# A change to a kernel

A Trainium2 kernel in raw Bass. Each change is traced through the code before it is run; then its result is given, and at the end why.

## The inputs

From the reference program:

~~~python
kernel_name = 'mk_xattn_ffn_d2_seqx_r8_37a8e2'
~~~

The reference program's inputs, by name, type and shape:

~~~text
x: float32 [16, 56, 256]
ctx_1024: float32 [16, 1500, 128]
L0_xattn_Wq: float32 [256, 256]
L0_xattn_bq: float32 [256]
L0_xattn_Wk: float32 [128, 256]
L0_xattn_bk: float32 [256]
L0_xattn_Wv: float32 [128, 256]
L0_xattn_bv: float32 [256]
L0_xattn_Wkv_dca: float32 [128, 512]
L0_xattn_bkv_dca: float32 [512]
L0_xattn_qn_w: float32 [16]
L0_xattn_qn_b: float32 [16]
L0_xattn_kn_w: float32 [16]
L0_xattn_kn_b: float32 [16]
L0_xattn_kn_dca_w: float32 [16]
L0_xattn_kn_dca_b: float32 [16]
L0_xattn_Wo: float32 [256, 256]
L0_xattn_bo: float32 [256]
L0_ffn_input_ids: int32 [4, 128]
L0_ffn_gate_w: float32 [16, 256]
L0_ffn_gate_b: float32 [16]
L0_ffn_W1: float32 [16, 176, 256]
L0_ffn_W3: float32 [16, 176, 256]
L0_ffn_W2: float32 [16, 256, 176]
L0_ffn_Ws1: float32 [176, 256]
L0_ffn_Ws3: float32 [176, 256]
L0_ffn_Ws2: float32 [256, 176]
L1_xattn_Wq: float32 [256, 2048]
L1_xattn_Wk: float32 [128, 2048]
L1_xattn_Wv: float32 [128, 2048]
L1_xattn_Wo: float32 [2048, 256]
L1_xattn_gq: float32 [128]
L1_xattn_gk: float32 [128]
L1_ffn_w_gate: float32 [832, 256]
L1_ffn_w_up: float32 [832, 256]
L1_ffn_w_down: float32 [256, 832]
~~~

## The kernel

This version passes the check below. Parts that the changes do not touch are left out, as marked.

~~~python
from contextlib import ExitStack
import numpy as np
import concourse.bass as bass
from concourse import mybir
F32 = mybir.dt.float32
BF16 = mybir.dt.bfloat16
F32R = mybir.dt.float32r
U32 = mybir.dt.uint32
ALU = mybir.AluOpType
ACT = mybir.ActivationFunctionType
X = mybir.AxisListType.X
P = 128
B, NQ, D = 16, 56, 256
C, H = 128, 16
HQ = H * NQ
HALF = HQ // 2
SEQ, DCA = 1500, 16
NK = 12
# ... lines 19 to 30 left out
RING = 4
# ... lines 32 to 36 left out
def first_splits(nc, g, ctx):
    sb = lambda n, s, d=F32: ctx.enter_context(nc.sbuf_tensor(f"n_{n}", s, d))
    N = lambda n: g.sem(f"n_{n}")
# ... lines 40 to 56 left out
def split_context(pool, g):
    pool.wait_ge(g.yT_in[0], 16)
    pool.tensor_tensor(g.yh[0][:, :], g.yT[0][:, :], g.ones[:, 0:1].broadcast_to([P, SEQ]), ALU.mult).then_inc(g.y_high, 1)
# ... lines 60 to 64 left out
def split_first_weights(dve, g):
# ... lines 66 to 69 left out
    for n, (t, m) in enumerate(((g.kbias, g.bmean), (g.wkv, g.wmean))):
        dve.wait_ge(g.w0_steps, 1 + n)
        dve.scalar_tensor_tensor(out=by_head(t[:, 0:D]), in0=m[:, :, None].broadcast_to([P, H, HD0]),
# ... lines 73 to 81 left out
def phase_keys(nc, g):
    with ExitStack() as ctx:
        sb = lambda n, s, d=F32: ctx.enter_context(nc.sbuf_tensor(f"n_{n}", s, d))
        N = lambda n: g.sem(f"n_{n}")
# ... lines 86 to 100 left out
        scaled, rooted, inverted = N("scaled"), N("rooted"), N("inverted")
# ... lines 102 to 113 left out
        held = lambda b: not isinstance(b, int) or 0 <= b < B
        later = lambda n: not isinstance(n, int) or n > 0
# ... lines 116 to 125 left out
        def _(sp):
            sp.dma_start(g.xbuf[0:E * CAP, :], g.a["empty"]).then_inc(g.empty_out, 16)
            sp.dma_start(g.ypairs[0:2 * T, :], g.a["zeros"]).then_inc(g.empty_out, 16)
            def step(b, i, pair):
# ... lines 130 to 134 left out
                if not isinstance(b, int) or b < B - 2:
# ... lines 136 to 146 left out
        def _(pool):
            def high_y(b, i, pair):
# ... lines 149 to 152 left out
                pool.tensor_tensor(yh[i][:, :], yT[i][:, :], g.ones[:, 0:1].broadcast_to([P, SEQ]), ALU.mult)\
# ... lines 154 to 161 left out
            def step(b, i, pair):
                for j in range(NK):
# ... lines 164 to 175 left out
                    if held(c):
# ... lines 177 to 180 left out
                        pool.tensor_tensor(by_head(khat[0:n, k % KH, :])[:, :, 0:HD0 - 1],
                                           by_head(kb[0:n, k % KB, :])[:, :, 0:HD0 - 1],
                                           rs[0:n, k, :].unsqueeze(2).broadcast_to([n, H, HD0 - 1]), ALU.mult)\
                            .then_inc(k_hat, 1)
                    if not isinstance(b, int) or b < B - 1:
# ... lines 186 to 191 left out
        def _(pe):
            pe.wait_ge(w_split, 2)
            def step(b, i, pair):
                if held(b):
                    pe.wait_ge(y_split, b + 1)
                def squared_heads(j, s):
                    n, unit = rows1(j), 2 * (NK * b + j) + s
                    high, low = yh[i][:, j * P:j * P + n], yl[i][:, j * P:j * P + n]
                    if later(unit - 2):
                        pe.wait_ge(slot_free, unit - 2)
# ... lines 202 to 231 left out
        def _(act):
            def roots(b):
                act.wait_ge(scaled, b + 1)
                act.activation(g.rk[:, b, :, :], g.rk[:, b, :, :], ACT.Sqrt).then_inc(rooted, 1)
            def step(b, i, pair):
                for j in range(NK):
                    def squares(s):
                        n, unit = rows1(j), 2 * (NK * b + j) + s
                        act.wait_ge(prod, unit + 1)
                        if later(unit - 2):
                            act.wait_ge(sq_free, unit - 2)
# ... lines 243 to 251 left out
                    if held(b):
# ... lines 253 to 258 left out
                        if isinstance(b, int) and b == 0 and j == 0:
# ... lines 260 to 275 left out
        def _(dve):
            dve.memset(eps0[:, :], 1e-6).then_inc(set_up, 1)
            dve.memset(g.rk[:, :, NK - 1, :], 1.0).then_inc(set_up, 1)
            dve.memset(v1[1][:, :, :, :], 1.0).then_inc(set_up, 1)
            dve.wait_ge(set_up, 6)
            def scale(b):
                dve.wait_ge(sq_free, 2 * NK * (b + 1))
                dve.tensor_scalar(g.rk[:, b, :, :], g.rk[:, b, :, :], 1.0 / HD1, 1e-5, ALU.mult, ALU.add)\
                    .then_inc(scaled, 1)
            def invert(b, j):
                dve.reciprocal(g.rk[:, b, j:j + 3, :], g.rk[:, b, j:j + 3, :]).then_inc(inverted, 1)
            def step(b, i, pair):
                for j in range(NK):
                    def sums(s):
                        n, unit = rows1(j), 2 * (NK * b + j) + s
                        dve.wait_ge(slot_free, unit + 1)
                        dve.tensor_reduce(g.rk[0:n, b, j, 8 * s:8 * s + 8],
# ... lines 293 to 319 left out
def phase_layernorm(nc, g, name):
    with ExitStack() as ctx:
# ... lines 322 to 331 left out
        def _(dve):
# ... lines 333 to 347 left out
            for n in range(0, 4, 2):
                dve.wait_ge(tr, n + 1)
                dve.tensor_copy(g.xnT[:, 0, n // 2 * HALF:(n // 2 + 1) * HALF], ps[n][:, 0:HALF]).then_inc(copied, 1)
        @block.scalar
        def _(act):
# ... lines 353 to 355 left out
            for n in range(1, 4, 2):
                act.wait_ge(tr, n + 1)
                act.activation(g.xnT[:, 1, n // 2 * HALF:(n // 2 + 1) * HALF], ps[n][:, 0:HALF], ACT.Copy).then_inc(copied, 1)
# ... lines 359 to 367 left out
def phase_queries0(nc, g):
    with ExitStack() as ctx:
        sb = lambda n, s, d=F32: ctx.enter_context(nc.sbuf_tensor(f"q0_{n}", s, d))
        S = lambda n: g.sem(f"q0_{n}")
# ... lines 372 to 376 left out
        in_done = S("in_done")
        q_psum, q_ready, c_psum, c_ready, sq_ready = S("q_psum"), S("q_ready"), S("c_psum"), S("c_ready"), S("sq_ready")
        sum_psum, rooted, inverted = S("sum_psum"), S("rooted"), S("inverted")
        qn_ready, qs_ready = S("qn_ready"), S("qs_ready")
        eps_set, qw_ready, d_psum, high, split, stored = [
            S(n) for n in ("eps_set", "qw_ready", "d_psum", "high", "split", "stored")]
# ... lines 383 to 398 left out
        def _(pe):
            def both(dst, lhs, rhs):
                for n in range(2):
                    mm = pe.matmul(dst[:, n, 0:HALF], lhs, rhs[:, n * HALF:(n + 1) * HALF], start=True, stop=True)
                return mm
            pe.wait_ge(in_done, 48)
            for half in range(2):
                for n in range(2):
                    for k in range(2):
                        mm = pe.matmul(ps[half][:, n, 0:HALF], wqa[:, k, half * P:(half + 1) * P],
                                       g.xnT[:, k, n * HALF:(n + 1) * HALF], start=(k == 0), stop=(k == 1))
# ... lines 410 to 423 left out
        def _(act):
            for half in range(2):
                act.wait_ge(c_psum, half + 1)
                act.activation(v2(sq[half]), ps[2 + half][:, :, 0:HALF], ACT.Square).then_inc(sq_ready, 1)
            high_weights(act, g)
            act.wait_ge(eps_set, 1)
            for half in range(2):
                act.wait_ge(sum_psum, half + 1)
                act.activation(v2(rq[half]), ps[half][:, :, 0:HALF], ACT.Sqrt, scale=1.0 / HD0, bias=eps[:, 0:1])\
                   .then_inc(rooted, 1)
            for half in range(2):
                act.wait_ge(d_psum, half + 1)
                act.activation(v2n(half, 0), ps[2 + half][:, :, 0:HALF], ACT.Copy).then_inc(high, 1)
        @block.vector
        def _(dve):
            dve.memset(eps[:, :], 1e-6).then_inc(eps_set, 1)
            dve.wait_ge(in_done, 48)
            for half in range(2):
                dve.wait_ge(q_psum, half + 1)
                dve.tensor_scalar(v2(qa[half]), ps[half][:, :, 0:HALF], g.cols[:, half, 0:1], None, ALU.add)\
                   .then_inc(q_ready, 1)
            for half in range(2):
                dve.wait_ge(sq_ready, half + 1)
                dve.tensor_copy(v2(qc[half]), ps[2 + half][:, :, 0:HALF]).then_inc(c_ready, 1)
# ... lines 448 to 460 left out
            for half in range(2):
                dve.wait_ge(high, half + 1)
                dve.tensor_tensor(v2n(half, 1), ps[2 + half][:, :, 0:HALF], v2n(half, 0), ALU.subtract)\
                    .then_inc(split, 1)
            split_weights(dve, g)
def phase_dca(nc, g):
    NKD = B * DCA
    GB = 4
    with ExitStack() as ctx:
        sb = lambda n, s, d=F32: ctx.enter_context(nc.sbuf_tensor(f"d_{n}", s, d))
        S = lambda n: g.sem(f"d_{n}")
# ... lines 472 to 485 left out
        y_in, w_in, eps_set, rep_ready = S("y_in"), S("w_in"), S("eps_set"), S("rep_ready")
        k_psum, k_steps, v_var, rooted, kT_psum, kT_ready, km_ready = [
            S(n) for n in ("k_psum", "k_steps", "v_var", "rooted", "kT_psum", "kT_ready", "km_ready")]
        v_psum, v_ready, s_psum, s_max, s_ready, p_ready, p_sum, p_inv, pn_ready = [
            S(n) for n in ("v_psum", "v_ready", "s_psum", "s_max", "s_ready", "p_ready", "p_sum", "p_inv", "pn_ready")]
        pT_psum, pT_ready, o_psum, o_ready = [S(n) for n in ("pT_psum", "pT_ready", "o_psum", "o_ready")]
# ... lines 492 to 501 left out
        def _(pe):
# ... lines 503 to 524 left out
            def scores(n):
                if n >= 2:
                    pe.wait_ge(s_ready, n - 1)
                for k in range(GB):
                    b = GB * n + k
                    for half in range(2):
                        mm = pe.matmul(sc[n % 2][0:NQ, (2 * k + half) * P:(2 * k + half + 1) * P],
                                       g.qs[half][:, b * NQ:(b + 1) * NQ],
                                       km[:, half, b, :, :].rearrange("p h k -> p (h k)"), start=True, stop=True)
                mm.then_inc(s_psum, 1)
            scores(0)
            scores(1)
            for n in range(G):
# ... lines 538 to 548 left out
                if n + 2 < G:
                    scores(n + 2)
# ... lines 551 to 561 left out
        def _(act):
# ... lines 563 to 565 left out
            def exponentials(n):
                act.wait_ge(s_ready, n + 1)
# ... lines 568 to 581 left out
        def _(pool):
            pool.memset(eps[:, :], 1e-6).then_inc(eps_set, 1)
            pool.wait_ge(y_in, 16)
            pool.tensor_copy(yrep[:, :, :, :], ydT[:, :].rearrange("p (b k) -> p b k", b=B).unsqueeze(2)
                             .broadcast_to([P, B, 8, DCA])).then_inc(rep_ready, 1)
        @block.vector
        def _(dve):
            kh = kk[:, :, :].rearrange("p t (h d) -> p (t h) d", d=HD0)
            sh = ksq[:, :, :].rearrange("p t (h d) -> p (t h) d", d=HD0)
            wide = lambda col: col.unsqueeze(2).broadcast_to([P, 2 * H, HD0])
# ... lines 592 to 605 left out
            def masked_values(n):
                dve.wait_ge(v_psum, n + 1)
                dve.tensor_tensor(vm[:, 2 * n:2 * n + 2, :].rearrange("p b (a c) -> p (b a) c", a=2),
                                  pv[:, :].rearrange("p (a c) -> p a c", a=4),
                                  g.blk[:, :].unsqueeze(1).broadcast_to([P, 4, P]), ALU.mult).then_inc(v_ready, 1)
# ... lines 611 to 616 left out
            for half in range(2):
                dve.tensor_tensor(km[:, half, :, :, :],
                                  kT[:, half, :].rearrange("p (b k) -> p b k", b=B).unsqueeze(2).broadcast_to([P, B, 8, DCA]),
                                  g.hmask[:, :].unsqueeze(1).unsqueeze(3).broadcast_to([P, B, 8, DCA]), ALU.mult)\
                   .then_inc(km_ready, 1)
            p3 = lambda n: pr[n % 2][:, :, :, :].rearrange("p b h k -> p (b h) k")
            along = lambda col: col.unsqueeze(2).broadcast_to([NQ, GB * H, DCA])
            def shift(n):
# ... lines 625 to 630 left out
                dve.tensor_tensor(p3(n), s3, along(smax[n % 2][:, :]), ALU.subtract).then_inc(s_ready, 1)
# ... lines 632 to 653 left out
def split_wq(pool, g, c):
    w, high, low = g.wq[c % 2][:, :, :], g.wqh[c % 2][:, :, :], g.wql[c % 2][:, :, :]
    pool.wait_ge(g.wq_in[c % 2], 16 * (c // 2) + 16)
    pool.tensor_tensor(high, w, g.ones[:, 0:1].unsqueeze(1).broadcast_to([P, 2, HC * HD1]), ALU.mult).then_inc(g.wq_high, 1)
    pool.wait_ge(g.wq_high, c + 1)
    pool.tensor_tensor(low, w, high, ALU.subtract).then_inc(g.wq_split, 1)
def phase_queries1(nc, g):
# ... lines 661 to 664 left out
    with ExitStack() as ctx:
        sb = lambda n, s, d=F32: ctx.enter_context(nc.sbuf_tensor(f"q1_{n}", s, d))
        S = lambda n: g.sem(f"q1_{n}")
# ... lines 668 to 682 left out
        sc_in, wk_in, sc_ready = S("sc_in"), [S("wk_in0"), S("wk_in1")], S("sc_ready")
        x_high, x_split = S("x_high"), S("x_split")
        wk_scaled, wk_high, wk_split = S("wk_scaled"), S("wk_high"), S("wk_split")
        q_psum, squared, summed, rooted, inverted, q_normed = [
            S(n) for n in ("q_psum", "squared", "summed", "rooted", "inverted", "q_normed")]
        qT_psum, q_high, q_low = S("qT_psum"), S("q_high"), S("q_low")
        out_psum, copied, q0_high, q0_split = S("out_psum"), S("copied"), S("q0_high"), S("q0_split")
        lowered, dve_lowered = [S("lowered0"), S("lowered1")], S("dve_lowered")
        block = ctx.enter_context(nc.Block())
        v2 = lambda t, half: t[:, :, half * HALF:(half + 1) * HALF]
# ... lines 693 to 724 left out
        def _(pool):
# ... lines 726 to 729 left out
            def key_weights_of(c):
# ... lines 731 to 733 left out
                pool.tensor_tensor(wkh[c % 2][:, :, :], wk[c % 2][:, :, :], g.ones[:, 0:1].unsqueeze(1).broadcast_to([P, HC, C]),
# ... lines 735 to 757 left out
        def _(pe):
# ... lines 759 to 781 left out
            def back(v, c, h, half):
# ... lines 783 to 788 left out
                dst = po[v % 2][:, 0:HALF]
# ... lines 790 to 800 left out
        def _(act):
# ... lines 802 to 820 left out
            def out(v, c, h, half):
# ... lines 822 to 825 left out
                for t in (qo, qe):
                    act.activation(t[place[n]][:, 8 * half:8 * half + 8, side * NQ:(side + 1) * NQ],
                                   po[v % 2][:, 0:HALF].rearrange("p (b q) -> p b q", q=NQ), ACT.Copy).then_inc(copied, 1)
# ... lines 829 to 841 left out
        def _(dve):
# ... lines 843 to 851 left out
            def normalise(u):
                dve.wait_ge(rooted, u + 1)
                dve.reciprocal(ss[:, u % 4, :], ss[:, u % 4, :]).then_inc(inverted, 1)
                dve.wait_ge(inverted, u + 1)
                if u >= 4:
                    dve.wait_ge(qT_psum, u - 3)
                dve.tensor_tensor(by_head(qn[u % 4]), by_head(pq[u % 4][0:TT, :]),
                                  ss[:, u % 4, :].unsqueeze(2).broadcast_to([TT, HC, HD1]), ALU.mult).then_inc(q_normed, 1)
# ... lines 860 to 881 left out
            for u in range(UNITS + BACK):
                if 0 <= u - 1 < UNITS:
                    normalise(u - 1)
# ... lines 885 to 922 left out
def phase_attention1(nc, g):
    rows = lambda j: P if j < NK - 1 else KR1
    LAG = 5
    SC = 2 * NK
    USES = SC + 2
    SPREAD = 3
    SLOT = 2 * SPREAD + 2
    slot_of = lambda unit: unit + (2 if unit >= SLOT else 0)
# ... lines 931 to 936 left out
    ACT_HALF = range(2, NK, 2)
    od = g.odram
    with ExitStack() as ctx:
# ... lines 940 to 943 left out
        S = [g.S0, sb("S1", [P, NK, HQ])]
# ... lines 945 to 947 left out
        ring = [ctx.enter_context(nc.psum_tensor(f"a1_ring{i}", [P, 512], F32)) for i in range(RING)]
        tb = ctx.enter_context(nc.psum_tensor(f"a1_tb", [P, 512], F32))
        ob = [ctx.enter_context(nc.psum_tensor(f"a1_ob{i}", [P, 512], F32)) for i in range(3)]
        N = lambda n: g.sem(f"a1_{n}")
        one_set = N("one_set")
        s_ready, s_scaled, mx_ready = N("s_ready"), N("s_scaled"), N("mx_ready")
        mT_ready, mT_taken, diag_ready = N("mT_ready"), N("mT_taken"), N("diag_ready")
        mb_psum, mb_ready, shifted = N("mb_psum"), N("mb_ready"), N("shifted")
        p_ready, p_used = N("p_ready"), N("p_used")
        rden_ready, on_ready = N("rden_ready"), N("on_ready")
        oT_ready, oT_copied, stored = N("oT_ready"), N("oT_copied"), g.o_stored
        dve_shifted = N("dve_shifted")
        m_psum, m_copied, act_scaled = N("m_psum"), N("m_copied"), N("act_scaled")
        block = ctx.enter_context(nc.Block())
        from_ = lambda b, least: not isinstance(b, int) or b >= least
        by_act = lambda unit: sum(2 * j + 1 <= unit for j in ACT_HALF)
        def steps(step):
            step(0, 0, 0, True, True, False, False)
            step(1, 0, 1, True, True, True, False)
            yield
            step(B - 2, B // 2 - 1, 0, True, True, True, True)
            step(B - 1, B // 2 - 1, 1, True, False, True, True)
            step(B, B // 2, 0, False, False, True, True)
            step(B + 1, B // 2, 1, False, False, False, True)
        @block.sync
        def _(sp):
            def load_next(b, i):
                if from_(b, 2):
                    sp.wait_ge(s_ready, SC * (b - 1))
                load_split(sp, g, b, i)
                sp.dma_start(Qh[i][:, :].bitcast(F32), g.qhdram[b]).then_inc(ys_in[i], 16)
                sp.dma_start(Ql[i][:, :].bitcast(F32), g.qldram[b]).then_inc(ys_in[i], 16)
            def refill(b, i):
                sp.wait_ge(p_used, NK * (b - 1))
                load_rows(sp, g, b, i)
            for i in range(2):
                sp.wait_ge(g.q_stored[i], 16 * NG)
            load_next(1, 1)
            sp.dma_start(g.wv[:, :, :], g.a["L1_WvT"].rearrange("h d c -> d h c")).then_inc(g.wv_in, 16)
            sp.dma_start(g.M[:, :, :], g.a["L1_Wo"].rearrange("h d n -> d h n")).then_inc(g.wo_in, 16)
            load_next(2, 0)
            with sp.Fori(0, B // 2 - 2) as u:
                for i in range(2):
                    load_next(2 * u + 3 + i, 1 - i)
                    refill(2 * u + 2 + i, i)
            load_next(B - 1, 1)
            refill(B - 2, 0)
            refill(B - 1, 1)
            sp.wait_ge(p_used, NK * (B - 1))
            sp.wait_ge(stored, 16 * (B // 2))
            sp.dma_start(g.ot0, od[0:B // 2].rearrange("b c n -> c b n")).then_inc(g.ot0_in, 16)
        @block.tensor
        def _(pe):
            def step(b, pair, i, front, nxt, back, end):
                def scores(j):
                    n = rows(j)
                    if j == 0:
                        pe.wait_ge(ys_in[i], 64 * pair + (64 if i else 32))
                    first = isinstance(b, int) and b == 0
                    for half in range(2):
                        use = slot_of(2 * j + half)
                        r = (USES * i + use) % RING
                        if use < 4:
                            if from_(b, 1):
                                pe.wait_ge(s_scaled, SC * b - 3 + use)
                        elif use in (SLOT + 4, SLOT + 5):
                            if from_(b, 1):
                                pe.wait_ge(mb_ready, 2 * (b - 1) + use - SLOT - 3)
                        else:
                            unit = use - 4 if use < SLOT + 4 else use - 6
                            if first and unit % 2 and unit // 2 in ACT_HALF:
                                pe.wait_ge(act_scaled, 8 * (ACT_HALF.index(unit // 2) + 1))
                            else:
                                pe.wait_ge(s_scaled, SC * b + unit + 1 - (by_act(unit) if first else 0))
                        cols = slice(half * HALF, (half + 1) * HALF)
                        dst = ring[r][0:n, 0:HALF]
                        high, low = yh[i][:, j * P:j * P + n], yl[i][:, j * P:j * P + n]
                        pe.matmul(dst, high, Qh[i][:, cols], start=True, stop=False)
                        pe.matmul(dst, high, Ql[i][:, cols], start=False, stop=False)
                        mm = pe.matmul(dst, low, Qh[i][:, cols], start=False, stop=True)
                        mm.then_inc(s_ready, 1)
                def output(bb, j, k_):
                    n = rows(j)
                    pe.wait_ge(p_ready, NK * bb + j + 1)
                    for k, (lo, hi) in enumerate(OI):
                        for q in range(lo, hi):
                            mm = pe.matmul(ob[k][:, (q - lo) * (C + 1):(q - lo + 1) * (C + 1)],
                                           S[k_][0:n, j, q * P:(q + 1) * P], y1[k_][0:n, j, :],
                                           start=(j == 0 and q == lo), stop=(j == NK - 1),
                                           skip_group_check=True)
                    mm.then_inc(p_used, 1)
                def maxima(k):
                    if k:
                        pe.wait_ge(mT_taken, 2 * (b - 1) + 1)
                    else:
                        pe.wait_ge(mx_ready, NK * b)
                        if from_(b, 3):
                            pe.wait_ge(oT_copied, 2 * (b - 2))
                    lo, hi = TI[k]
                    for q in range(lo, hi):
                        mm = pe.transpose(tb[:, (q - lo) * P:(q - lo + 1) * P], mx[1 - i][:, q * P:(q + 1) * P], g.ident[:, :])
                    mm.then_inc(mT_ready, 1)
                def spread():
                    if isinstance(b, int) and b == 1:
                        pe.wait_ge(one_set, 3)
                    for half in range(2):
                        pe.wait_ge(diag_ready, FT * b - (0 if half else FT - TI[0][1]))
                        if front:
                            pe.wait_ge(s_scaled, SC * b + SLOT - 4 + half + 1)
                        pe.matmul(ring[(USES * i + SLOT + half) % RING][:, 0:HALF], ones[:, :],
                                  diag[:, half * HALF:(half + 1) * HALF], start=True, stop=True).then_inc(mb_psum, 1)
                def transposes_out(k):
                    lo, hi = TI[k]
                    pe.wait_ge(on_ready, 3 * (b - 1))
                    if k:
                        pe.wait_ge(oT_copied, 2 * (b - 2) + 1)
                    else:
                        pe.wait_ge(mT_taken, 2 * b if back else 2 * B)
                    for q in range(lo, hi):
                        mm = pe.transpose(tb[:, (q - lo) * P:(q - lo + 1) * P], on[:, q, :], g.ident[:, :])
                    mm.then_inc(oT_ready, 1)
                def weights(lo, hi):
                    for m in range(lo, hi):
                        if m == 0:
                            pe.wait_ge(g.wo_in, 16)
                            pe.wait_ge(g.wv_in, 16)
                        if m >= 3:
                            pe.wait_ge(m_copied, m - 2)
                        for k in range(2):
                            mm = pe.matmul(ob[m % 3][:, k * D:(k + 1) * D], g.wv[:, 2 * m + k, :], g.M[:, 2 * m + k, :],
# ... lines 1078 to 1085 stand in the diff
                        maxima(0)
                    if end and j < LAG:
                        for t in ((NK - LAG - 1 + j,) if j < LAG - 1 else (NK - 2, NK - 1)):
                            output(b - 2, t, i)
                    if back and j == 1:
                        maxima(1)
                    if back and j == SPREAD:
                        spread()
                    if back and j > LAG:
                        if j == LAG + 1:
                            pe.wait_ge(y1_in[1 - i], 32 * (pair + i))
                            if isinstance(b, int) and b == 1:
                                pe.wait_ge(m_copied, NM)
                            if from_(b, 2):
                                pe.wait_ge(on_ready, 3 * (b - 1))
                        output(b - 1, j - LAG - 1, 1 - i)
                    if end and j in (LAG + 1, LAG + 2):
                        transposes_out(j - LAG - 1)
            pe.wait_ge(one_set, 2)
            s = steps(step)
            next(s)
            with pe.Fori(0, B // 2 - 2) as u:
                for i in range(2):
                    step(2 * u + 2 + i, u + 1, i, True, True, True, True)
            for _ in s:
                pass
        @block.vector
        def _(dve):
            for i in range(2):
                dve.memset(y1[i][:, :, C:C + 1], 1.0).then_inc(one_set, 1)
            def shift(b, k, j, by):
                n = rows(j)
                dve.tensor_tensor(S[k][0:n, j, :], S[k][0:n, j, :], by[0:n, :], ALU.subtract).then_inc(dve_shifted, 1)
            def normalise(b):
                for k, (lo, hi) in enumerate(OI):
                    den = ob[k][:, 0:(hi - lo) * (C + 1)].rearrange("p (a n) -> p a n", n=C + 1)
                    ins = dve.reciprocal(rden[:, lo:hi], den[:, :, C])
                ins.then_inc(rden_ready, 1)
                dve.wait_ge(rden_ready, b - 1)
                for k, (lo, hi) in enumerate(OI):
                    den = ob[k][:, 0:(hi - lo) * (C + 1)].rearrange("p (a n) -> p a n", n=C + 1)
                    dve.tensor_tensor(on[:, lo:hi, :], den[:, :, 0:C],
                                      rden[:, lo:hi].unsqueeze(2).broadcast_to([P, hi - lo, C]), ALU.mult)\
                       .then_inc(on_ready, 1)
            def reduced(b, k):
                lo, hi = TI[k]
# ... lines 1132 to 1165 stand in the diff
                        if first:
                            for k in range(2):
                                dve.wait_ge(g.q_stored[k], 16 * NG)
                            dve.tensor_copy(ones[:, :], g.ones[:, :]).then_inc(one_set, 1)
                        dve.wait_ge(s_scaled, SC * b + 4)
                        dve.tensor_tensor(mx[i][:, :], S[i][:, 0, :], S[i][:, 1, :], ALU.max).then_inc(mx_ready, 2)
                    if back and j == 1:
                        reduced(b, 1)
                    if front and j >= 2:
                        dve.wait_ge(s_scaled, SC * b + 2 * j + 2 - (by_act(2 * j + 1) if first else 0))
                        if first and j in ACT_HALF:
                            dve.wait_ge(act_scaled, 8 * (ACT_HALF.index(j) + 1))
                        dve.wait_ge(mx_ready, NK * b + j)
                        dve.tensor_tensor(mx[i][0:n, :], mx[i][0:n, :], S[i][0:n, j, :], ALU.max).then_inc(mx_ready, 1)
                if first:
                    dve.sem_inc(s_scaled, len(ACT_HALF))
            s = steps(step)
            next(s)
            with dve.Fori(0, B // 2 - 2) as u:
                for i in range(2):
                    step(2 * u + 2 + i, u + 1, i, True, True, True, True)
            for _ in s:
                pass
        @block.gpsimd
        def _(pool):
            def step(b, pair, i, front, nxt, back, end):
                last = isinstance(b, int) and b == B
                for j in range(NK):
                    n = rows(j)
                    if back and not (last and j in DVE_LAST) and not (isinstance(b, int) and b == B - 1 and j in DVE_END):
                        if j == 0 or last and j == 1:
                            pool.wait_ge(mb_ready, 2 * b)
                        pool.tensor_tensor(S[1 - i][0:n, j, :], S[1 - i][0:n, j, :], (mb2 if last else mb)[0:n, :], ALU.subtract)\
                            .then_inc(shifted, 1)
            s = steps(step)
            next(s)
            with pool.Fori(0, B // 2 - 2) as u:
                for i in range(2):
                    step(2 * u + 2 + i, u + 1, i, True, True, True, True)
            for _ in s:
                pass
        @block.scalar
        def _(act):
            def step(b, pair, i, front, nxt, back, end):
                ended, last = (isinstance(b, int) and b == v for v in (B - 1, B))
                by_pool = lambda j: j + 1 - sum(k <= j for k in (DVE_LAST if last else DVE_END if ended else ()))
                def scaled(j):
                    n, r = rows(j), slot_of(2 * j + 1) % RING
                    act.wait_ge(s_ready, 2 * j + 2)
                    for h in range(8):
                        act.activation(S[i][0:n, j, HALF + h * NQ:HALF + (h + 1) * NQ], ring[r][0:n, h * NQ:(h + 1) * NQ],
                                       ACT.Copy, scale=g.rk[0:n, b, j, 8 + h:9 + h]).then_inc(act_scaled, 1)
                def weights(lo, hi):
# ... lines 1219 to 1222 left out
                joined = isinstance(b, int) and b == 1
                if isinstance(b, int) and b == 0:
                    for j in ACT_HALF:
                        scaled(j)
# ... lines 1227 to 1229 left out
                if back:
# ... lines 1231 to 1235 left out
                    if from_(b, 2) and not last:
                        act.wait_ge(shifted, NK * (b - 1))
                    for half in range(2):
                        r = (USES * i + SLOT + half) % RING
                        act.wait_ge(mb_psum, 2 * (b - 1) + half + 1)
                        act.activation((mb2 if last else mb)[:, half * HALF:(half + 1) * HALF], ring[r][:, 0:HALF], ACT.Copy)\
                           .then_inc(mb_ready, 1)
                for j in range(NK):
                    n = rows(j)
                    if joined and j in (0, 1):
                        weights(*WEIGHTS[j + 4])
                    if back:
                        if ended and j in DVE_END:
                            act.wait_ge(dve_shifted, DVE_END.index(j) + 1)
                        elif last and j in DVE_LAST:
# ... lines 1251 to 1253 left out
                        act.activation(S[1 - i][0:n, j, :], S[1 - i][0:n, j, :], ACT.Exp).then_inc(p_ready, 1)
                    if end and j in (LAG - 2, LAG - 1):
                        k = j - LAG + 2
                        lo, hi = TI[k]
                        if k == 0 and from_(b, 3):
                            act.wait_ge(stored, 16 * (b - 2))
                        act.wait_ge(oT_ready, 2 * (b - 2) + k + 1)
# ... lines 1261 to 1296 left out
def phase_attention0(nc, g):
    rows = lambda j: P if j < NK - 1 else KR0
# ... lines 1299 to 1303 left out
    with ExitStack() as ctx:
        sb = lambda n, s, d=F32: ctx.enter_context(nc.sbuf_tensor(f"a0_{n}", s, d))
        two = lambda n, s, d=F32: [sb(f"{n}{i}", s, d) for i in range(2)]
        N = lambda n: g.sem(f"a0_{n}")
        kT, qc, v1, octx, kT_in, v_in, qc_in = g.kT, g.qc, g.v1, g.octx, g.kT_in, g.v_in, g.qc_in
        kh, kl = two("kh", [P, 2, SEQ0], F32R), two("kl", [P, 2, SEQ0], F32R)
        QH, QL, QM = [two(n, [P, 2, HALF], F32R) for n in ("QH", "QL", "QM")]
        pr = sb("pr", [P, 4, 2, HALF])
# ... lines 1312 to 1321 left out
        s_ready, p_ready, p_used = N("s_ready"), N("p_ready"), N("p_used")
        o_copied, den_ready, rec_ready, o_ready = N("o_copied"), N("den_ready"), N("rec_ready"), N("o_ready")
        block = ctx.enter_context(nc.Block())
        held = lambda b: not isinstance(b, int) or 0 <= b < B
        later = lambda n: not isinstance(n, int) or n > 0
# ... lines 1327 to 1335 left out
        def _(sp):
            def step(p, i, pair):
                if held(p + 1) and held(p):
                    if later(p):
                        sp.wait_ge(p_used, NK * p)
# ... lines 1341 to 1355 left out
        def _(pe):
# ... lines 1357 to 1383 left out
            def scores(b, i, j):
                n, t = rows(j), NK * b + j
                if j == 0:
                    pe.wait_ge(ql_built, 2 * b + 2)
                    pe.wait_ge(k_low, 3 * b + 3)
                high, low = [m[i][:, :, j * P:j * P + n] for m in (kh, kl)]
                for half in range(2):
                    if j == 0:
                        pe.wait_ge(qm_ready, 2 * b + half + 1)
                    if later(2 * t + half - 2):
                        pe.wait_ge(p_ready, 2 * t + half - 2)
                    dst = sc[(2 * j + half) % 3][0:n, 0:HALF]
                    pe.matmul(dst, high[:, half], QM[i][:, half, :], start=True, stop=False)
                    pe.matmul(dst, high[:, half], QL[i][:, half, :], start=False, stop=False)
                    pe.matmul(dst, low[:, half], QM[i][:, half, :], start=False, stop=True).then_inc(s_ready, 1)
            def products(b, i, pair, j):
                n, t = rows(j), NK * b + j
# ... lines 1401 to 1410 left out
                mm.then_inc(p_used, 1)
# ... lines 1412 to 1423 left out
            def step(p, i, pair):
                for s in range(0, NK, 2):
                    if held(p):
                        scores(p, i, s)
                    groups(p, i, BETWEEN.get(s, ()))
                    if held(p):
                        scores(p, i, s + 1)
# ... lines 1431 to 1444 left out
        def _(act):
            def high(b, i, chunk):
                lo, hi = CHUNKS[chunk]
                act.wait_ge(kT_in, 16 * b + 16)
                if chunk == 0 and later(b - 1):
                    act.wait_ge(s_ready, 2 * NK * (b - 1))
                act.activation(kh[i][:, :, lo:hi], kT[:, :, lo:hi], ACT.Copy).then_inc(k_high, 1)
            def step(p, i, pair):
                for s in range(NK):
                    if held(p):
                        n, t = rows(s), NK * p + s
                        for unit in range(2):
                            act.wait_ge(s_ready, 2 * t + unit + 1)
                            if unit == 0 and later(t - 3):
                                act.wait_ge(p_used, t - 3)
                            act.activation(pr[0:n, s % 4, unit, :], sc[(2 * s + unit) % 3][0:n, 0:HALF], ACT.Exp).then_inc(p_ready, 1)
# ... lines 1461 to 1464 left out
        def _(pool):
# ... lines 1466 to 1469 left out
            def spread(dst, i, n, half):
                return pool.tensor_tensor(dst[i][:, half, :].rearrange("p (h q) -> p h q", h=8),
                                          qc[i][:, 2 * half + n, :].unsqueeze(1).broadcast_to([P, 8, NQ]),
                                          g.hmask[:, :].unsqueeze(2).broadcast_to([P, 8, NQ]), ALU.mult)
# ... lines 1474 to 1479 left out
            def spread_low(b, i, half):
                if half == 0 and later(b - 1):
                    pool.wait_ge(s_ready, 2 * NK * (b - 1))
                spread(QL, i, 1, half).then_inc(ql_built, 1)
            def divide(b):
                pool.wait_ge(rec_ready, b + 1)
                by_round = lambda m: m[:, :].rearrange("p (r q) -> p r q", r=4)
                pool.tensor_tensor(octx[:, :, b, :] if isinstance(b, int) else octx[:, :, bass.ds(b, 1), :][:, :, 0],
# ... lines 1488 to 1507 left out
        def _(dve):
# ... lines 1509 to 1516 left out
            def step(p, i, pair):
                for s in range(0, NK, 2):
                    if s == PV and held(p - 1):
                        dve.wait_ge(p_used, NK * p)
# ... lines 1521 to 1526 left out
                    if s == NK - 2 and held(p + 1):
# ... lines 1528 to 1534 left out
                        dve.scalar_tensor_tensor(out=dm[:, :, :], in0=mcol[:, :].unsqueeze(2).broadcast_to([QP, 8, QP]),
                                                 scalar=-1.0,
                                                 in1=g.ident[0:QP, 0:QP].unsqueeze(1).broadcast_to([QP, 8, QP]),
                                                 op0=ALU.mult, op1=ALU.mult).then_inc(dm_ready, 1)
                    if s == NK - 2 and held(p + 1):
                        b = p + 1
                        if later(b - 1):
                            dve.wait_ge(s_ready, 2 * NK * (b - 1))
                        for half in range(2):
                            dve.wait_ge(mrow, 2 * b + half + 1)
                            dve.tensor_tensor(QM[1 - i][:, half, :], pre[0][:, half, 0:HALF], QH[1 - i][:, half, :], ALU.add)\
# ... lines 1546 to 1550 left out
def phase_project0(nc, g):
    with ExitStack() as ctx:
        sb = lambda n, s, d=F32: ctx.enter_context(nc.sbuf_tensor(f"p0_{n}", s, d))
        N = lambda n: g.sem(f"p0_{n}")
# ... lines 1555 to 1575 left out
        def _(dve):
# ... lines 1577 to 1581 left out
            dve.tensor_tensor(g.x[:, :, :], g.x[:, :, :], bo[:, :].unsqueeze(1).broadcast_to([TT, NT, D]), ALU.add)\
# ... lines 1583 to 1588 left out
def phase_project1(nc, g):
    with ExitStack() as ctx:
        sb = lambda n, s, d=F32: ctx.enter_context(nc.sbuf_tensor(f"p1_{n}", s, d))
        N = lambda n: g.sem(f"p1_{n}")
# ... lines 1593 to 1605 left out
        def _(pe):
            for half in range(2):
                pe.wait_ge(ot_in[half], 16)
                for h in range(H):
                    for dk in range(2):
                        mm = pe.matmul(ps[4 + 2 * half + dk][:, 0:HALF].rearrange("p (b q) -> p b q", b=NB),
# ... lines 1612 to 1630 left out
        def _(dve):
            sum_ternary(dve, g)
            for half in range(2):
                dve.wait_ge(acc_ready, half + 1)
                for dk in range(2):
                    dve.tensor_copy(sumT[:, dk, half * HALF:(half + 1) * HALF], ps[4 + 2 * half + dk][:, 0:HALF])\
# ... lines 1637 to 1643 left out
def phase_moe(nc, g):
    SLOTS = E * CAP
    NOE = 99.0
    with ExitStack() as ctx:
        sb = lambda n, s, d=F32: ctx.enter_context(nc.sbuf_tensor(f"m_{n}", s, d))
        N = lambda n: g.sem(f"m_{n}")
# ... lines 1650 to 1656 left out
        rows = sb("rows", [TT, 2, NT, D + 1])
# ... lines 1658 to 1665 left out
        th = [spare[n][:, T + HALF:T + HALF + FF] for n in range(2)]
        hs, ts = [spare[n][:, 0:T] for n in range(2)], [spare[n][:, T:T + HALF] for n in range(2)]
        yg = rows[:, :, :, 0:D]
# ... lines 1669 to 1684 left out
        from_ = lambda e, least: not isinstance(e, int) or e >= least
# ... lines 1686 to 1691 left out
        at_stage = lambda n, lag: not isinstance(n, int) or lag <= n < E + lag
# ... lines 1693 to 1719 left out
        def _(pool):
            pool.wait_ge(c_in, 16 * 6)
            pool.tensor_copy(rows[:, :, :, D], pair_id[:, :, :]).then_inc(rows_ready, 1)
            pool.tensor_tensor(rows[:, 1, :, 0:D], g.xn[:, :, :], g.ones[0:TT, 0:1].unsqueeze(1).broadcast_to([TT, NT, D]),
# ... lines 1724 to 1727 left out
            for t in range(NT):
                for k in range(2):
                    pool.indirect_dma_start(
                        out=xbuf, out_offset=bass.IndirectOffsetOnAxis(ap=su[:, k * NT + t:k * NT + t + 1], axis=0),
                        in_=rows[:, k, t, :], in_offset=None).then_inc(scattered, 16)
# ... lines 1733 to 1742 left out
        def _(pe):
# ... lines 1744 to 1750 left out
            def shared_part(part):
                m = FB if part else P
                for gu_ in range(2):
                    for half in range(2):
                        for k in range(2):
                            mm = pe.matmul(ps[1 + 2 * gu_ + half][0:m, 0:HALF],
                                           w13[:, E, k, gu_, part * P:part * P + m],
                                           g.xnT[:, k, half * HALF:(half + 1) * HALF], start=(k == 0), stop=(k == 1))
# ... lines 1759 to 1765 left out
            for t in reversed(range(NT - 1)):
                mm = pe.matmul(ps[0][0:TT, (t + 1) * E:NT * E].rearrange("p (t e) -> p t e", e=E), g.ones[0:TT, 0:TT],
                               A[:, t:t + 1, :].broadcast_to([TT, NT - 1 - t, E]), start=False, stop=(t == 0),
# ... lines 1769 to 1780 left out
            at = lambda t, e: t[:, e:e + 1] if isinstance(e, int) else t[:, bass.ds(e, 1)]
            def step(n, pair, i):
                if at_stage(n, 0):
                    pe.wait_ge(x_in[i], 16 * pair + 16)
                    if from_(n, 2):
# ... lines 1786 to 1789 left out
                if at_stage(n, 1):
                    e = n - 1
                    pe.wait_ge(xT_ready, e + 1)
                    if from_(n, 3):
# ... lines 1794 to 1799 left out
                if at_stage(n, 2):
                    e = n - 2
                    pe.wait_ge(h_ready, e + 1)
                    if from_(n, 4):
# ... lines 1804 to 1806 left out
                if at_stage(n, 3):
                    e = n - 3
                    pe.wait_ge(hT_ready, 2 * (e + 1))
                    if from_(n, 5):
# ... lines 1811 to 1824 left out
        def _(act):
            act.activation(rows[:, 0, :, 0:D], g.xn[:, :, :], ACT.Copy).then_inc(rows_ready, 1)
# ... lines 1827 to 1832 left out
            for part in range(2):
                m = FB if part else P
                for half in range(2):
# ... lines 1836 to 1838 left out
                    act.activation(ts[half][0:m, :], ps[1 + half][0:m, 0:HALF], ACT.Tanh, scale=0.5)\
                       .then_inc(sh_tanh, 1)
            def step(n, pair, i):
                if at_stage(n, 1):
                    e = n - 1
                    act.wait_ge(gu_psum, e + 1)
                    if from_(n, 3):
                        act.wait_ge(gated, e - 1)
                    act.activation(th[1 - i][:, :], bGU[1 - i][:, 0:FF], ACT.Tanh, scale=0.5).then_inc(e_tanh, 1)
                if at_stage(n, 2):
                    e = n - 2
                    act.wait_ge(hT_psum, e + 1)
                    if from_(n, 4):
# ... lines 1852 to 1854 left out
                if at_stage(n, 3):
                    e = n - 3
                    act.wait_ge(y_psum, e + 1)
                    if from_(n, 5):
# ... lines 1859 to 1868 left out
        def _(dve):
# ... lines 1870 to 1874 left out
            def bt(col):
                return col.unsqueeze(2).broadcast_to([TT, NT, E])
            def be(row):
                return row.unsqueeze(1).broadcast_to([TT, NT, E])
# ... lines 1879 to 1936 left out
            dve.tensor_tensor(a3(w), a3(w), den[:, :].unsqueeze(1).broadcast_to([TT, 2, NT]), ALU.mult).then_inc(side, 1)
            for part in range(2):
                m = FB if part else P
                for half in range(2):
                    t_ = ts[half][0:m, :]
                    h_ = hs[part][0:m, half * HALF:(half + 1) * HALF]
                    dve.wait_ge(sh_tanh, 2 * part + half + 1)
                    dve.scalar_tensor_tensor(out=h_, in0=t_, scalar=1.0, in1=ps[1 + half][0:m, 0:HALF],
                                             op0=ALU.add, op1=ALU.mult).then_inc(sh_steps, 1)
                    dve.wait_ge(sh_steps, 4 * part + 2 * half + 1)
                    dve.tensor_tensor(h_, h_, ps[3 + half][0:m, 0:HALF], ALU.mult).then_inc(sh_steps, 1)
# ... lines 1948 to 1951 left out
            def step(n, pair, i):
                if at_stage(n, 0):
                    dve.wait_ge(x_in[i], 16 * pair + 16)
                    dve.tensor_copy(slot_pair[:, n:n + 1] if isinstance(n, int) else slot_pair[:, bass.ds(n, 1)],
                                    xe[i][:, D:D + 1]).then_inc(pair_ready, 1)
                    dve.wait_ge(xT_psum, n + 1)
                    if from_(n, 2):
                        dve.wait_ge(gu_psum, n - 1)
                    dve.tensor_copy(xeT[i][:, :], bT[i][:, 0:2 * P]).then_inc(xT_ready, 1)
                if at_stage(n, 1):
                    e = n - 1
                    dve.wait_ge(e_tanh, e + 1)
                    if from_(n, 3):
# ... lines 1965 to 2016 left out
def phase_bitlinear(nc, g):
    with ExitStack() as ctx:
        sb = lambda n, s, d=F32: ctx.enter_context(nc.sbuf_tensor(f"b_{n}", s, d))
        N = lambda n: g.sem(f"b_{n}")
# ... lines 2021 to 2048 left out
        def _(pe):
# ... lines 2050 to 2063 left out
            def tile(t, i, last):
                if not last:
                    if isinstance(t, int) and t == 0:
# ... lines 2067 to 2091 left out
        def _(act):
            def tanh(t, first):
                act.wait_ge(gu_psum, t + 1)
                if first:
# ... lines 2096 to 2109 left out
            for n in range(1, 4, 2):
                act.wait_ge(xT_psum, n + 1)
                act.activation(xqT[:, 1, n // 2 * HALF:(n // 2 + 1) * HALF], turned[n][:, 0:HALF], ACT.Identity,
# ... lines 2113 to 2119 left out
        def _(dve):
# ... lines 2121 to 2143 left out
            for n in range(0, 4, 2):
                dve.wait_ge(xT_psum, n + 1)
                dve.tensor_scalar(xqT[:, 0, n // 2 * HALF:(n // 2 + 1) * HALF], turned[n][:, 0:HALF], MAGIC, None, ALU.subtract)\
                    .then_inc(xT_ready, 1)
            def quantised(t, i):
# ... lines 2149 to 2151 left out
                if not isinstance(t, int) or t >= 2:
# ... lines 2153 to 2168 left out
            def add(t, i):
                dve.wait_ge(d_psum, t + 1)
                dve.wait_ge(h_steps, HS * t + HS)
                xs = g.x[:, t, :] if isinstance(t, int) else g.x[:, bass.ds(t, 1), :][:, 0]
# ... lines 2173 to 2194 left out
def build(nc, a, out):
    with ExitStack() as ctx:
# ... lines 2197 to 2201 left out
        g.rk = sb("rk", [P, B, NK, H])
# ... lines 2203 to 2247 left out
def laid_out(i):
    rows = lambda w: w.reshape(2, P, -1).transpose(1, 0, 2)
# ... lines 2250 to 2269 left out
    a = {
# ... lines 2271 to 2276 left out
        "L0_Wk": wk0, "L0_Wkd": wkd, "L0_Wvd": wvd, "ydT": i["ctx_1024"][:, SEQ - DCA:].transpose(2, 0, 1).reshape(C, B * DCA), "bk0": np.broadcast_to(bk0, (P, D)), "bkd": bkd[None],
        "dif": dif, "sel": sel, "den1": den1, "cols0": cols.transpose(1, 0, 2),
        "L0_Wq": rows(i["L0_xattn_Wq"]),
        "L0_Wv": wv0,
        "bv0": np.stack([bv0.reshape(2, P).T, bvd.reshape(2, P).T], 1), "L0_Wo": rows(i["L0_xattn_Wo"]),
        "L0_WoR": woR.reshape(P, 4, D),
        "bo0": np.broadcast_to(i["L0_xattn_bo"], (TT, D)),
# ... lines 2284 to 2293 left out
    a["gw"] = rows(i["L0_ffn_gate_w"].T)
    a["gb"] = np.broadcast_to(i["L0_ffn_gate_b"], (TT, E))
    a["eid"] = np.broadcast_to(np.arange(E, dtype=np.float32) - 99, (TT, E))
    token = np.arange(NT)[None, None, :] * TT + np.arange(TT)[:, None, None]
    a["WgT"], a["WuT"] = rows(i["L1_ffn_w_gate"].T), rows(i["L1_ffn_w_up"].T)
# ... lines 2299 to 2320 left out
~~~

## The check

Each version is built for the chip and then run in the instruction-level simulator with its race detector on. The run must end, and the outputs must be finite and agree with the reference within bounds. A version can fail by a data race, a semaphore race, a deadlock, NaN or inf, wrong values, a read of memory that it has not written, or a refusal by the build. The simulator fills memory that was never written with NaN and refuses most reads of bytes that still belong to an earlier tile.

## Change 1, to the kernel above

~~~diff
--- before.py
+++ after.py
@@ -1078,8 +1078,9 @@
                                            start=True, stop=True)
                         mm.then_inc(m_psum, 1)
                 for j in range(NK):
-                    if front:
+                    if front and j % 2 == 0:
                         scores(j)
+                        scores(j + 1)
                     if isinstance(b, int) and b == 1 and j in WEIGHTS:
                         weights(*WEIGHTS[j])
                     if back and j == 1:
@@ -1132,34 +1133,38 @@
                 dve.wait_ge(mT_ready, 2 * (b - 1) + k + 1)
                 dve.tensor_reduce(mcol[:, lo:hi], tb[:, 0:(hi - lo) * P].rearrange("p (a n) -> p a n", n=P),
                                   X, ALU.max).then_inc(mT_taken, 1)
+            def scaled(b, i, j):
+                n, first = rows(j), isinstance(b, int) and b == 0
+                if from_(b, 2):
+                    dve.wait_ge(p_used, NK * (b - 2) + j + 1)
+                for half in range(1 if first and j in ACT_HALF else 2):
+                    r = (USES * i + slot_of(2 * j + half)) % RING
+                    dve.wait_ge(s_ready, SC * b + 2 * j + half + 1)
+                    rk = g.rk[0:n, b, j, 8 * half:8 * half + 8]
+                    dve.tensor_tensor(
+                        S[i][0:n, j, half * HALF:(half + 1) * HALF].rearrange("p (h q) -> p h q", h=8),
+                        ring[r][0:n, 0:HALF].rearrange("p (h q) -> p h q", h=8),
+                        rk.unsqueeze(2).broadcast_to([n, 8, NQ]), ALU.mult).then_inc(s_scaled, 1)
             def step(b, pair, i, front, nxt, back, end):
                 first, last = (isinstance(b, int) and b == v for v in (0, B))
                 if last:
                     shift(B - 2, i, DVE_END[0], mb)
                 for j in range(NK):
                     n = rows(j)
+                    if end and j == LAG + 1:
+                        dve.wait_ge(p_used, NK * (b - 1))
+                        if from_(b, 3):
+                            dve.wait_ge(oT_ready, 2 * (b - 2))
+                        normalise(b)
                     if last and j == 2:
                         shift(B - 2, i, DVE_END[1], mb)
                         dve.wait_ge(mb_ready, 2 * B)
                     if last and j >= 2:
                         for k in DVE_LAST[0:2] if j == 2 else DVE_LAST[2:] if j == LAG + 1 else ():
                             shift(B - 1, 1 - i, k, mb2)
-                    if end and j == LAG:
-                        dve.wait_ge(p_used, NK * (b - 1))
-                        if from_(b, 3):
-                            dve.wait_ge(oT_ready, 2 * (b - 2))
-                        normalise(b)
-                    if front:
-                        if from_(b, 2):
-                            dve.wait_ge(p_used, NK * (b - 2) + j + 1)
-                        for half in range(1 if first and j in ACT_HALF else 2):
-                            r = (USES * i + slot_of(2 * j + half)) % RING
-                            dve.wait_ge(s_ready, SC * b + 2 * j + half + 1)
-                            rk = g.rk[0:n, b, j, 8 * half:8 * half + 8]
-                            dve.tensor_tensor(
-                                S[i][0:n, j, half * HALF:(half + 1) * HALF].rearrange("p (h q) -> p h q", h=8),
-                                ring[r][0:n, 0:HALF].rearrange("p (h q) -> p h q", h=8),
-                                rk.unsqueeze(2).broadcast_to([n, 8, NQ]), ALU.mult).then_inc(s_scaled, 1)
+                    if front and j % 2 == 0:
+                        scaled(b, i, j)
+                        scaled(b, i, j + 1)
                     if back and j == 1:
                         reduced(b, 0)
                     if front and j == 1:
~~~

### Trace

1. Hunks in order.
 - PE `step`: `scores(j)` on every j becomes `scores(j)`, `scores(j + 1)` on even j. Touches `ring[0..3]` (PSUM), `s_ready`, and the waits on `s_scaled`, `mb_ready`, `act_scaled`.
 - DVE: a new function `scaled(b, i, j)` holds the old inline block (wait `p_used`, wait `s_ready`, read `ring[r]`, write `S[i]`, increment `s_scaled`).
 - DVE: `normalise(b)` moves from j == LAG (5) to j == LAG + 1 (6), ahead of the `last` shifts (waits `p_used`, `oT_ready`; writes `rden`, `on`).
 - DVE: the inline block is replaced by `scaled(j)`, `scaled(j + 1)` on even j, ahead of that j's maxima.

2. Ring order in a middle step (b = 4, i = 0). SLOT = 8, so units 0..7 take uses 0..7, the spread takes 8, 9, and units 8..23 take uses 10..25. Does pairing break this order around `spread()` at j = 3? PE now runs units 0..3 (j=0), 4..7 (j=2), spread (j=3), 8..11 (j=4). Uses stay in order 0..13, since SPREAD is odd. Closed.

3. Deadlock in the middle step?
 - PE at j=2 needs s_scaled up to SC*b+4; DVE gives that in `scaled(0)`, `scaled(1)` at its j=0, before it waits for `mT_ready` at j=1. PE issues `maxima(0)` and `maxima(1)` at j=1, before j=2. Closed.
 - `spread()` needs SC*b+5 and SC*b+6, units 4 and 5, which come from `scaled(2)` at DVE j=2. `scaled(3)` there needs units 6, 7, issued by PE at j=2. Closed.
 - PE at j=4 puts `scores(5)` ahead of `output(b-2, 10)` and `output(b-2, 11)`. Uses 12, 13 wait `mb_ready` 2*(b-1)+1 and +2, which ACT raises near the head of its step after `mb_psum` and `shifted` NK*(b-1). Neither printed wait needs those outputs. ACT lines 1231 to 1235 are left out.

4. `normalise` at DVE j=6 waits `p_used` NK*(b-1), completed by PE at j=4, whose scores need only `scaled(3)` and mb. PE at j=6 needs for `scores(7)` units 10, 11, that is `scaled(5)` at DVE j=4, ahead of `normalise`. PE then waits `on_ready` 3*(b-1), which `normalise` gives before `scaled(6)`. `scaled(6)`, `scaled(7)` need units 12..15, issued before that `on_ready` wait. No cycle in the printed lines.

5. `p_used` in `scaled(b, i, j+1)`: the wait is NK*(b-2)+j+2 in the early member of a pair. For `scaled(5)` it is NK*(b-2)+6, and t = 0..5 of batch b-2 ran in the previous step. For `scaled(7)` at j=6 it is +8, t=7, PE j=1. For `scaled(11)` at j=10 it is +12, t=11, PE j=4. All are earlier. NK = 12 is even, so no `scores(12)` arises. Closed.

6. Step b = 0 takes different waits. ACT_HALF = 2, 4, 6, 8, 10; for those j, DVE handles half 0 and ACT handles half 1 by `act.activation(S[i][0:n, j, HALF + ...], ring[r][0:n, ...]` eight times, incrementing `act_scaled`. There `back` is false, so no spread uses 8, 9. Who last held each bank when uses 12 and 13 are written?
 - Unit 10: use 12, bank 12 % 4 = 0. Previous holder: use 4 (unit 4, j=2 half 0, read by DVE).
 - Unit 11: use 13, bank 1. Previous holder: use 5 (unit 5, j=2 half 1), read by ACT, with `r = slot_of(2 * j + 1) % RING` = 5 % 4 = 1.

7. What wait do uses 12, 13 make at b = 0? `elif use in (SLOT + 4, SLOT + 5): if from_(b, 1): pe.wait_ge(mb_ready, ...)`. `from_(0, 1)` is false, so none; the `else` with `act_scaled` is not reached. The bank's reuse must be ordered through earlier PE waits.
 - `scores(4)`: use 10 gives unit 6, wait s_scaled 0+7-by_act(6) = 6. Use 11 gives unit 7, wait 8-1 = 7.
 - DVE's s_scaled increments are units 0, 1, 2, 3, 4, 6, 7: seven by the end of `scaled(3)`.
 So at unit 11 PE knows that DVE finished units 0..4, 6, 7. Unit 4 is covered, so bank 0 is safe. Unit 5 on ACT is not counted in s_scaled.

8. Was unit 5 covered through DVE before? In the old order DVE at j=2 did unit 4 and then the maximum: `if first and j in ACT_HALF: dve.wait_ge(act_scaled, 8 * (ACT_HALF.index(j) + 1))`, that is act_scaled >= 8, all eight reads of bank 1. Only then came j=3 with units 6, 7. A count of 7 therefore implied ACT had finished with bank 1.
 In the new order DVE at j=2 runs `scaled(2)` (unit 4), `scaled(3)` (units 6, 7; s_scaled = 7), and only afterwards the maximum that waits `act_scaled` 8. The count of 7 no longer implies anything about ACT.

9. Is there another path from ACT's reads of unit 5 to PE's unit 11? In b = 0 PE's `weights` need b == 1, `maxima` and `spread` need `back`, and outputs need `end` or `back`. The waits on `act_scaled` in `scores` apply when the unit being released is odd with its half in ACT_HALF: use 9 does not occur, use 15 gives unit 9 and wait 16, later than use 13. Uses 4..7 release units 0..3, never unit 5. DVE's `scaled(3)` waits only `s_ready` 7 and 8 (its `p_used` wait needs b >= 2). No path is printed.

10. Can the two meet in time? ACT starts at s_ready 6 and issues eight activations of 56 columns, each with a pointer scale; the Trainium skill gives about 280 ns plus 0.83 ns per element for an ACTIVATE with one pointer operand, with back-to-back ones overlapping by about 93 ns, so roughly 1.9 µs in all. DVE meanwhile does three reads of 448 columns from PSUM (units 4, 6, 7), of the same order. PE then issues units 8 to 10 and unit 11's three matmuls into bank 1. The margin is thin, and nothing orders it. PE overwriting a bank that ACT reads is a PSUM access by two engines on one bank × quadrant, which the skill says the hardware does not arbitrate.

11. The other ACT units in b = 0: unit 9 (use 11, bank 3) is reused by use 15, unit 13 by use 19, unit 17 by use 23; each takes the `act_scaled` branch (16, 24, 32). Unit 21 (use 25) is reused in step 1 at use 3, which waits s_scaled 24. That needs `dve.sem_inc(s_scaled, len(ACT_HALF))` after the loop, behind the act_scaled 40 wait at j=10. Closed. Only bank 1 at unit 11 is open.

12. The last steps: at b = B, `normalise` and `DVE_LAST[2:]` share j = 6 with `normalise` first. `normalise` waits on PE outputs of batch B-2 at j <= 4 and the shifts come after, so that order closes against the printed lines. Operand forms and shapes in `scaled` are unchanged, so no build refusal follows.

13. Weighing: no certain deadlock and no unwritten read was found. The fault is the loss of the transitive order in step 0: PE's unit 11 writes `ring[1]` while ACT may still read unit 5 there. It is missing on every schedule as an ordering, though the bytes may happen to come out right. With the race detector on, an unordered PSUM write against a read is the expected first failure, ahead of any wrong value.

Verdict before the run: it fails with a data race (chance of passing: 5 in 100).

### Result

The version failed with a data race.

~~~text
PsumBankConflict: PSUM bank conflict (core 0): PE WRITE(a1_ring1) and the earlier Activation READ(a1_ring1) both use PSUM bank 1, partitions 0-31, and nothing orders them: the earlier instruction is Activation instruction #1786 and engine PE is only synchronized with Activation instructions through #1778.
Prior Instruction I-17986 : ACT Activation out=[dt.float32@p1_S0_set+2632:[[10752, 128], [1, 56]]] in=[dt.float32@a1_ring1_set+392:[[512, 128], [1, 56]], 0, dt.float32@rk_set+47:[[3072, 128], [1, 1]], 0] func=ActivationFunctionType.Copy  update:S[a1_act_scaled]++1
Current Instruction I-15238 :  PE Matmult out=[dt.float32@a1_ring1_set:[[512, 128], [1, 448]]] in=[dt.float32r@a1_Qh0_set+448:[[896, 128], [1, 448]], dt.float32r@a1_yh0_set+640:[[1500, 128], [1, 128]]] start_tensor_calc=True stop_tensor_calc=False tile_size=(128, 128) tile_position=(0, 0) 
~~~

## Trying a fix

Steps 7 to 9 found it. Activation #1786 is the eighth read of unit 5 (392 = 7 * 56); the Matmult at yh0+640 is j = 5, half 1, use 13, bank 1. PE must wait `act_scaled` 8 there; a wait in DVE would hold up its pairing.

~~~diff
--- before.py
+++ after.py
@@ -1014,4 +1014,6 @@
                             if from_(b, 1):
                                 pe.wait_ge(mb_ready, 2 * (b - 1) + use - SLOT - 3)
+                            elif use == SLOT + 5:
+                                pe.wait_ge(act_scaled, 8)
                         else:
                             unit = use - 4 if use < SLOT + 4 else use - 6
~~~

At b = 0 use 13 now follows all eight ACT reads of unit 5. ACT needs only `s_ready` 6 for them, which PE has issued at j = 2, so no cycle arises. Use 12 stays covered by `s_scaled` 7, and uses 15, 19 and 23 keep their own `act_scaled` waits. Later increments come from ACT in order, so the new wait is no semaphore race. The risk left is a second fault in left-out lines or in the moved `normalise`. Chance of passing: 88 in 100.

The patched version passed the check.

The run confirms that the wait for eight `act_scaled` increments before use 13 at b = 0 closes the fault, and neither a deadlock nor a second fault appeared; the patched version was not run on a chip. It cures: the bank reuse needs exactly that order. From unit 11 on, PE no longer overlaps those eight ACT reads; its earlier matmuls still may, and the pairing stays. The moved `normalise` passed with the rest, not alone. No other printed reuse needs mending.

## Why change 1 failed

The rule is from the Trainium skill's page "PSUM — Partial Sum Buffer": two engines on one bank and quadrant are not arbitrated, and where the two accesses overlap a chip can raise `PSUM_COLLISION` and return wrong data, near the edge of the overlap even without the error. Before the change, DVE's j = 2 maximum met `act_scaled` 8 before units 6 and 7 were scaled, so the count that PE awaited also stood for ACT's finished reads.

The trace in hindsight. The forecast of a data race was right. Steps 6 to 9 decided it: no wait for uses 12 and 13 at b = 0, and a `s_scaled` count of 7 that no longer stands behind `act_scaled` 8.

Step 11 errs in "Unit 21 (use 25) is reused in step 1 at use 3, which waits s_scaled 24". `slot_of` gives unit 21 use 23, bank 3, reused at step 1's use 1, which waits 24 − 3 + 1 = 22. DVE reaches only 19 before its `sem_inc` of 5, which follows the `act_scaled` 40 wait, so the bank is still ordered.

Step 3 left ACT's unprinted lines open, and step 12 rests on the unprinted `DVE_LAST`. The patched version passed with all of the change's hunks kept, so in the simulator neither doubt showed as a fault.

To carry over. When work on one engine is moved ahead of a wait on another engine's semaphore, recheck each later consumer that relied on its count to imply that wait. In a PSUM ring shared by two readers, do so for the special first step, where some reuse waits are skipped.
